# A change to a kernel

A Trainium2 kernel in raw Bass. Each change is traced through the code before it is run; then its result is given, and at the end why.

## The inputs

From the reference program:

~~~python
kernel_name = 'mk_recurrent_d1_jaxref_r4_cfdb0b'
_drawn_inputs = setup_inputs
def setup_inputs(seed: int=0):
    np.random.seed(seed)
    _w = jnp.asarray
    def _L0_attn_setup():
        import jax, jax.numpy as jnp
        import numpy as np
        B, T, D, H = (4, 512, 256, 16)
        HD = D // H
        def l2_norm(x, eps=1e-12):
            return x / jnp.maximum(jnp.linalg.norm(x, axis=-1, keepdims=True), eps)
        key = jax.random.key(seed)
        ks = jax.random.split(key, 11)
        std = 0.02
        w = lambda k, shape: jax.random.normal(k, shape, jnp.float32) * std
        return dict(x=jax.random.normal(ks[0], (B, T, D), jnp.float32), Wq=w(ks[1], (D, D)), Wk=w(ks[2], (D, D)), Wv=w(ks[3], (D, D)), Wgamma=w(ks[4], (D, H)), Wf1=w(ks[5], (D, HD)), Wf2=w(ks[6], (HD, D)), Wog1=w(ks[7], (D, HD)), Wog2=w(ks[8], (HD, D)), norm_w=jnp.ones((D,), jnp.float32), Wo=w(ks[9], (D, D)))
    _L0_attn_in = _L0_attn_setup()
    def _L0_ffn_setup():
        import jax, jax.numpy as jnp
        import numpy as np
        B, S, D = (2, 512, 256)
        E, K, DFF = (8, 2, 4 * 256)
        EPS_GATE = 1e-08
        EPS_LN = 1e-05
        key = jax.random.key(seed)
        ks = jax.random.split(key, 4)
        scaled = lambda k, shape, fan: jax.random.normal(k, shape, jnp.float32) / np.sqrt(fan).astype(np.float32)
        return {'x': jax.random.normal(ks[0], (B, S, D), jnp.float32), 'Wg': scaled(ks[1], (D, E), D), 'bg': jnp.zeros((E,), jnp.float32), 'W1': scaled(ks[2], (E, D, DFF), D), 'b1': jnp.zeros((E, DFF), jnp.float32), 'W2': scaled(ks[3], (E, DFF, D), DFF), 'b2': jnp.zeros((E, D), jnp.float32), 'gamma': jnp.ones((D,), jnp.float32), 'beta': jnp.zeros((D,), jnp.float32)}
    _L0_ffn_in = _L0_ffn_setup()
    _d = {'L0_attn_x': _L0_attn_in['x'], 'L0_attn_Wq': _L0_attn_in['Wq'], 'L0_attn_Wk': _L0_attn_in['Wk'], 'L0_attn_Wv': _L0_attn_in['Wv'], 'L0_attn_Wgamma': _L0_attn_in['Wgamma'], 'L0_attn_Wf1': _L0_attn_in['Wf1'], 'L0_attn_Wf2': _L0_attn_in['Wf2'], 'L0_attn_Wog1': _L0_attn_in['Wog1'], 'L0_attn_Wog2': _L0_attn_in['Wog2'], 'L0_attn_norm_w': _L0_attn_in['norm_w'], 'L0_attn_Wo': _L0_attn_in['Wo'], 'L0_ffn_Wg': _L0_ffn_in['Wg'], 'L0_ffn_bg': _L0_ffn_in['bg'], 'L0_ffn_W1': _L0_ffn_in['W1'], 'L0_ffn_b1': _L0_ffn_in['b1'], 'L0_ffn_W2': _L0_ffn_in['W2'], 'L0_ffn_b2': _L0_ffn_in['b2'], 'L0_ffn_gamma': _L0_ffn_in['gamma'], 'L0_ffn_beta': _L0_ffn_in['beta']}
    _x0 = _d['L0_attn_x']
    _d['L0_attn_x'] = jax.random.normal(jax.random.fold_in(jax.random.key(seed), 1), (8, 512, 256), dtype=_x0.dtype)
    del _x0
    return _d
def setup_inputs(seed=0):
    import zlib
    import numpy as np
    out = dict(_drawn_inputs(seed))
    spreads = {'L0_attn_norm_w': (1.0, 0.2),
     'L0_ffn_bg': (0.0, 0.1),
     'L0_ffn_b1': (0.0, 0.365),
     'L0_ffn_b2': (0.0, 0.1),
     'L0_ffn_gamma': (1.0, 0.2),
     'L0_ffn_beta': (0.0, 0.404)}
    factors = {'L0_attn_Wgamma': 8.0,
     'L0_attn_Wf1': 8.0,
     'L0_attn_Wf2': 8.0,
     'L0_attn_Wog1': 8.0,
     'L0_attn_Wog2': 8.0}
    for name, (base, spread) in spreads.items():
        noise = np.random.default_rng([zlib.crc32(name.encode()), seed]).standard_normal(out[name].shape)
        drawn = base * np.exp(spread * noise) if base else spread * noise
        out[name] = jnp.asarray(drawn.astype(out[name].dtype))
    for name, factor in factors.items():
        out[name] = (out[name] * factor).astype(out[name].dtype)
    return out
~~~

## The kernel

This version passes the check below. Parts that the changes do not touch are left out, as marked.

~~~python
from contextlib import ExitStack
import concourse.bass as bass
from concourse import mybir
F32 = mybir.dt.float32
ALU = mybir.AluOpType
ACT = mybir.ActivationFunctionType
AX = mybir.AxisListType
P = 128
B, T, D = 8, 512, 256
H, HD = 16, 16
E, DFF = 8, 1024
KC = D // P
FC = DFF // P
NT = B * T // P
NTB = T // P
REC = 5 * HD
A_, F_, K_, Q_, V_ = (HD * n for n in range(5))
MT = 256
MH = MT // P
NM = (2 * B * T - E) // MT + E
RING = 16
NP = RING // 2
NCH = T // RING
ROW = HD + 1
PREP = 8
CHAIN = 10
EPS = 1e-5
ZR = 3
ZP = NM * MT // NT // ZR
RS = 4
OB = 6
SL = 4
FR = 16
XW = D + 1
HEAD = 4
WOVEN = NCH - 4
LAG = 5
STATS = ((0, 4), (4, 8), (8, 16), (16, 24), (24, 32))
NORMS = tuple((q, q + 4) for q in range(0, NT - 4, 4)) + ((NT - 4, NT - 1), (NT - 1, NT))
GM = 8
def build(nc, x, wq, wk, wv, wgamma, wf1, wf2, wog1, wog2, norm_w, wo,
          wg, bg, w1, b1, w2, b2, gamma, beta, out):
    ctx = ExitStack()
    with ctx:
        def sb(name, shape):
            return ctx.enter_context(nc.sbuf_tensor(name, shape, F32))
        def ps(name, shape):
            return ctx.enter_context(nc.psum_tensor(name, shape, F32))
        def sem(name):
            return ctx.enter_context(nc.semaphore(name))
        rec_d = nc.dram_tensor("rec_d", [NCH, RING, B, H, REC], F32, kind="Internal").ap()
        xs_d = nc.dram_tensor("xs_d", [NM * MT, XW], F32, kind="Internal").ap()
        y_d = nc.dram_tensor("y_d", [NM * MT, D], F32, kind="Internal").ap()
        og_d = nc.dram_tensor("og_d", [NT, P, D], F32, kind="Internal").ap()
        o_d = nc.dram_tensor("o_d", [NCH, RING, B, D], F32, kind="Internal").ap()
        x_acc = sb("x_acc", [P, NT, XW])
        ident = sb("ident", [P, P])
        tri = sb("tri", [P, P])
        ones = sb("ones", [P, P])
        zero = sb("zero", [ZP, ZR * XW])
# ... lines 61 to 66 left out
        wts = sb("wts", [P, 2 * 2 * KC * DFF])
# ... lines 68 to 71 left out
        b1_sb = sb("b1_sb", [P, E * FC])
        b2_sb = sb("b2_sb", [1, E, D])
        bg_bc = sb("bg_bc", [P, E])
        gam_bc = sb("gam_bc", [P, D])
        bet_bc = sb("bet_bc", [P, D])
        stats = sb("stats", [P, NT, 6])
        nmean = sb("nmean", [P, NT])
        var = sb("var", [P, NT])
        rstd = sb("rstd", [P, NT])
        shift = sb("shift", [P, NT])
        lt = sb("lt", [P, 3, GM])
        neghalf = sb("neghalf", [P, NT])
        logits = sb("logits", [P, NT, E])
        gw = sb("gw", [P, 5, NT, E])
# ... lines 86 to 102 left out
        xg = [work[:, o2 + n * MH * XW:o2 + (n + 1) * MH * XW].rearrange("p (s d) -> p s d", s=MH) for n in range(2)]
        o3 = o2 + 2 * MH * XW
        ysb = [work[:, o3 + n * MH * D:o3 + (n + 1) * MH * D].rearrange("p (s d) -> p s d", s=MH) for n in range(2)]
# ... lines 106 to 114 left out
        etab = ctx.enter_context(nc.sbuf_tensor("etab", [P, NM], mybir.dt.int32))
        slot = sb("slot", [P, NT, 2])
        idx = ctx.enter_context(nc.sbuf_tensor("idx", [P, 2 * NT], mybir.dt.uint32))
        ysum = sb("ysum", [P, NT])
        ynm = sb("ynm", [P, NT])
        ysq = sb("ysq", [P, NT])
        yrs = sb("yrs", [P, NT])
        ysh = sb("ysh", [P, NT])
        junk = sb("junk", [P, 2, D])
        szg = sb("szg", [P, SL, D])
        rbh = sb("rbh", [P, 2, RING, REC])
        state = sb("state", [P, 2, HD, HD])
        decayed = sb("decayed", [P, HD, HD])
# ... lines 128 to 134 left out
        psA = [ps(f"psA{n}", [P, 512]) for n in range(2)]
        psB = [ps(f"psB{n}", [P, 512]) for n in range(2)]
        psF = [ps(f"psF{n}", [P, 512]) for n in range(2)]
        psT = [ps(f"psT{n}", [P, 512]) for n in range(2)]
# ... lines 139 to 147 left out
        s_c = sem("s_c")
        s_pool0 = sem("s_pool0")
# ... lines 150 to 186 left out
        s_zero = sem("s_zero")
        s_gate1 = sem("s_gate1")
        s_idx = sem("s_idx")
# ... lines 190 to 194 left out
        s_xg = [sem(f"s_xg{n}") for n in range(2)]
        s_xgT = sem("s_xgT")
        s_xgs = sem("s_xgs")
        s_yd = [sem(f"s_yd{n}") for n in range(2)]
        s_h = sem("s_h")
        s_hb = sem("s_hb")
        s_y = sem("s_y")
        s_ys = sem("s_ys")
        s_first = [sem(f"s_first{n}") for n in range(2)]
        s_both = [sem(f"s_both{n}") for n in range(2)]
        s_sum = sem("s_sum")
        s_ynm = sem("s_ynm")
        s_sq = sem("s_sq")
        s_yp = sem("s_yp")
        s_yr = sem("s_yr")
        s_yn = sem("s_yn")
        s_zm = sem("s_zm")
        s_z = sem("s_z")
        s_sz = sem("s_sz")
        s_g2 = sem("s_g2")
        s_rb = [sem(f"s_rb{n}") for n in range(2)]
        s_prep = sem("s_prep")
# ... lines 217 to 241 left out
        o_r = o_d.rearrange("n t b d -> n b t d")
        xs_z = xs_d.rearrange("(n p r) d -> n p (r d)", p=ZP, r=ZR)
        xs_v = xs_d.rearrange("(t s p) d -> t p s d", s=MH, p=P)
        y_v = y_d.rearrange("(t s p) d -> t p s d", s=MH, p=P)
        w1_v = w1.rearrange("e (c p) n -> e p c n", p=P)
        w2_v = w2.rearrange("e (m p) n -> e p m n", p=P)
        N_W, N_C = 10, 7
        block = ctx.enter_context(nc.Block())
        def per_tile(eng, step, s=2):
            for n in range(s):
                step(n, n, True, False)
            with eng.Fori(1, NT // s - 1) as turn:
                for u in range(s):
                    step(turn * s + u, u, False, False)
            for n in range(NT - s, NT):
                step(n, n % s, False, True)
        @block.sync
        def _(sp):
            def load_x(g):
                for n in range(*STATS[g]):
                    sp.dma_start(x_acc[:, n, 0:D], x_v[n]).then_inc(s_x[g], 16)
            load_x(0)
            for n, w in enumerate((wf1, wog1)):
# ... lines 265 to 267 left out
            for w, lo, hi in ((wv, 0, D), (wgamma, D, D + H), (wg, D + H, D + H + E)):
                sp.dma_start(w_vgg[:, :, lo:hi], w.rearrange("(c p) n -> p c n", p=P)).then_inc(s_w, 16)
            sp.wait_ge(s_pool0, 1)
            for n, w in enumerate((wf2, wog2)):
                sp.dma_start(w_up[n * HD:(n + 1) * HD, n * D:(n + 1) * D], w).then_inc(s_w, 16)
            sp.dma_start(bg_bc[:, :], bg.partition_broadcast(P)).then_inc(s_w, 16)
            for g in range(1, len(STATS)):
                load_x(g)
            sp.dma_start(wo_sb[:, :, :], wo.rearrange("(c p) n -> p c n", p=P)).then_inc(s_c, 16)
            for c in range(KC):
                sp.dma_start(nw[:, c:c + 1], norm_w.rearrange("(p a) -> p a", a=1)[c * P:(c + 1) * P]).then_inc(s_c, 16)
            sp.dma_start(b1_rows[:, :], b1.rearrange("e (m p) -> (e m) p", p=P)).then_inc(s_c, 16)
            sp.dma_start(b2_sb[:, :, :], b2.rearrange("(a e) n -> a e n", a=1)).then_inc(s_c, 16)
            sp.dma_start(gam_bc[:, :], gamma.partition_broadcast(P)).then_inc(s_c, 16)
            sp.dma_start(bet_bc[:, :], beta.partition_broadcast(P)).then_inc(s_c, 16)
            sp.wait_ge(s_pool0, 2)
            def spill(n):
                u4 = n % RS
                sp.wait_ge(s_og, n + 1)
                sp.dma_start(og_d[n], ogs[:, u4, :]).then_inc(s_ogd[u4], 16)
                sp.wait_ge(s_rec, n + 1)
                sp.wait_ge(s_f, n + 1)
                sp.wait_ge(s_v, n + 1)
                sp.dma_start(rec_w[n], rec[:, u4, :, :].rearrange("p h c -> p (h c)")).then_inc(s_recd[u4], 16)
            def load_chunk(c, u):
                sp.dma_start(rbh[:, u, :, :], rec_r[c]).then_inc(s_rb[u], 16)
            def store_chunk(c):
                sp.dma_start(o_w[c], obh[:, c % OB, :, :]).then_inc(s_od[c % OB], 16)
            def next_chunk(c):
                sp.wait_ge(s_o, (c + 1) * NP)
                sp.wait_ge(s_recd[(c + 2) % RS], 16 * ((c + 2) // RS + 1))
                load_chunk(c + 2, c % 2)
            for n in range(NT):
                spill(n)
                if n < 2:
                    sp.wait_ge(s_recd[n % RS], 16)
                    load_chunk(n, n)
                sp.dma_start(xs_z[n], zero[:, :]).then_inc(s_zero, 16)
                done, at = divmod(n - HEAD + 1, NP)
                if at == 0 and done > 0:
                    next_chunk(done - 1)
# ... lines 309 to 311 left out
                next_chunk(c)
                store_chunk(c)
            for u in range(2):
                sp.wait_ge(s_yd[u], 16 * ((NM + 1 - u) // 2))
            for u in range(RS):
                sp.wait_ge(s_ogd[u], 16 * (NT // RS))
            def fetch(n):
                sp.wait_ge(s_od[n % OB], 16 * (n // OB + 1))
                if n >= FR:
                    sp.wait_ge(s_oT, n - FR + 1)
                if n >= SL:
                    sp.wait_ge(s_mul, n - SL + 1)
                sp.dma_start(f_on[:, n % FR, :], o_r[n]).then_inc(s_fl[n % SL], 16)
                sp.dma_start(fog[:, n % SL, :], og_d[n]).then_inc(s_fl[n % SL], 16)
            def fetch_x(n):
                if n >= SL:
                    sp.wait_ge(s_out[n % SL], 16 * (n // SL))
                sp.dma_start(fx[:, n % SL, :], x_v[n]).then_inc(s_xl[n % SL], 16)
            def store(n):
                sp.wait_ge(s_res, n + 1)
                sp.dma_start(out_v[n], fx[:, n % SL, :]).then_inc(s_out[n % SL], 16)
            for n in range(2):
                fetch(n)
# ... lines 335 to 354 left out
            for u in range(SL):
                sp.wait_ge(s_out[u], 16 * (NT // SL))
        @block.gpsimd
        def _(pool):
            pool.memset(w_up[:, :], 0.0).then_inc(s_pool0, 1)
            pool.memset(zero[:, :], 0.0).then_inc(s_pool0, 1)
            pool.memset(ident[:, :], 0.0).then_inc(s_id, 1)
            pool.memset(tri[:, :], 1.0).then_inc(s_id, 1)
            pool.memset(ones[:, :], 1.0).then_inc(s_id, 1)
            pool.memset(neghalf[:, :], -0.5).then_inc(s_id, 1)
            for row, first, step in ((down8, E, -1), (thr, 0, MT), (tidx, 0, 1)):
                pool.iota(row[:, :], [[step, row.shape[1]]], base=first, channel_multiplier=0,
                          allow_small_or_imprecise_dtypes=True).then_inc(s_id, 1)
            pool.wait_ge(s_id, 7)
            pool.affine_select(out=ident[:, :], in_=ident[:, :], compare_op=ALU.not_equal, fill=1.0,
                               base=0, pattern=[[-1, P]], channel_multiplier=1).then_inc(s_id, 1)
            pool.affine_select(out=tri[:, :], in_=tri[:, :], compare_op=ALU.is_gt, fill=0.0,
                               base=0, pattern=[[1, P]], channel_multiplier=-1).then_inc(s_id, 1)
            def scales(g):
                lo, hi = STATS[g]
                pool.wait_ge(s_var, g + 1)
                pool.tensor_tensor(rstd[:, lo:hi], var[:, lo:hi], neghalf[:, lo:hi], ALU.pow).then_inc(s_pr, 1)
                pool.wait_ge(s_pr, g + 1)
                pool.tensor_tensor(shift[:, lo:hi], nmean[:, lo:hi], rstd[:, lo:hi], ALU.mult).then_inc(s_rstd, hi - lo)
            def factors(n, u, first, last):
                pool.wait_ge(s_f2, n + 1)
                pool.wait_ge(s_gam, n + 1)
                pool.tensor_tensor(f2[:, u, :].rearrange("p (h c) -> p h c", h=H), f2[:, u, :].rearrange("p (h c) -> p h c", h=H),
                                   gam[:, u, :].unsqueeze(2).broadcast_to([P, H, HD]), ALU.mult).then_inc(s_fg, 1)
                pool.wait_ge(s_ss, n + 1)
                pool.tensor_scalar(ssm[:, u, :], ss[:, u, :], 1e-24, None, ALU.max).then_inc(s_ssm, 1)
                pool.wait_ge(s_ssm, n + 1)
                if not first:
                    pool.wait_ge(s_kn, n - 1)
                pool.tensor_tensor(rinv[:, u, :], ssm[:, u, :], neghalf[:, 0:H], ALU.pow).then_inc(s_ng, 1)
# ... lines 390 to 393 left out
                scales(n + 2)
            for n in range(3, NT):
                factors(n, n % 2, False, False)
            pool.wait_ge(s_zero, 16 * NT)
            pool.wait_ge(s_slot, 2)
            pool.wait_ge(s_xn, NT)
            pool.wait_ge(s_gate1, 1)
            pool.tensor_copy(idx[:, :], slot[:, :, :].rearrange("p t c -> p (t c)")).then_inc(s_idx, 1)
            pool.wait_ge(s_idx, 1)
            def scatter(n, c):
                pool.indirect_dma_start(xs_d, bass.IndirectOffsetOnAxis(idx[:, 2 * n + c:2 * n + c + 1], 0),
                                        x_acc[:, n, :], None).then_inc(s_sc, 16)
            for n in range(NT):
                scatter(n, 0)
            pool.wait_ge(s_sc, 16 * NT)
            pool.tensor_copy(x_acc[:, :, D], gs[:, 4, :]).then_inc(s_idx, 1)
            pool.wait_ge(s_idx, 2)
            for n in range(NT):
                scatter(n, 1)
            pool.wait_ge(s_sc, 32 * NT)
            for u in range(2):
                pool.wait_ge(s_yd[u], 16 * ((NM + 1 - u) // 2))
            def gather_first(g):
                for n in range(g * GM, (g + 1) * GM):
                    pool.indirect_dma_start(x_acc[:, n, 0:D], None, y_d,
                                            bass.IndirectOffsetOnAxis(idx[:, 2 * n:2 * n + 1], 0)).then_inc(s_first[g % 2], 16)
            def gather_second(g):
                pool.wait_ge(s_first[g % 2], 16 * GM * (g // 2 + 1))
                for n in range(g * GM, (g + 1) * GM):
                    pool.indirect_dma_start(x_acc[:, n, 0:D], None, y_d,
                                            bass.IndirectOffsetOnAxis(idx[:, 2 * n + 1:2 * n + 2], 0),
                                            compute_op=ALU.add).then_inc(s_both[g % 2], 16)
            def spreads(g):
                lo, hi = g * GM, (g + 1) * GM
                pool.wait_ge(s_sq, hi)
                pool.tensor_scalar(ysq[:, lo:hi], ysq[:, lo:hi], 1.0 / D, EPS, ALU.mult, ALU.add).then_inc(s_yp, 1)
                pool.wait_ge(s_yp, 2 * g + 1)
                pool.tensor_tensor(yrs[:, lo:hi], ysq[:, lo:hi], neghalf[:, lo:hi], ALU.pow).then_inc(s_yp, 1)
                pool.wait_ge(s_yp, 2 * g + 2)
                pool.wait_ge(s_ynm, g + 1)
                pool.tensor_tensor(ysh[:, lo:hi], ynm[:, lo:hi], yrs[:, lo:hi], ALU.mult).then_inc(s_yr, 1)
            def affine(n):
                pool.wait_ge(s_yn, n + 1)
                pool.tensor_tensor(x_acc[:, n, 0:D], x_acc[:, n, 0:D], gam_bc[:, :], ALU.mult).then_inc(s_zm, 1)
                pool.wait_ge(s_zm, n + 1)
                pool.tensor_tensor(x_acc[:, n, 0:D], x_acc[:, n, 0:D], bet_bc[:, :], ALU.add).then_inc(s_z, 1)
            def gate(n):
                pool.wait_ge(s_sz, n + 1)
                pool.tensor_tensor(x_acc[:, n, 0:D], x_acc[:, n, 0:D], szg[:, n % SL, :], ALU.mult).then_inc(s_g2, 1)
            pool.wait_ge(s_c, 16 * N_C)
            gather_first(0)
            gather_first(1)
            gather_second(0)
            spreads(0)
            for g in range(NT // GM):
                if g + 1 < NT // GM:
                    gather_second(g + 1)
                if g + 2 < NT // GM:
                    gather_first(g + 2)
                for n in range(g * GM, (g + 1) * GM):
                    affine(n)
                    if n % GM >= 2:
                        gate(n - 2)
                if g + 1 < NT // GM:
                    spreads(g + 1)
                for n in range((g + 1) * GM - 2, (g + 1) * GM):
                    gate(n)
            def out_scales(q):
                lo, hi = NORMS[q]
                pool.wait_ge(s_fv, q + 1)
                pool.tensor_tensor(rstd[:, lo:hi], var[:, lo:hi], neghalf[:, lo:hi], ALU.pow).then_inc(s_fp, 1)
                pool.wait_ge(s_fp, q + 1)
                pool.tensor_tensor(shift[:, lo:hi], nmean[:, lo:hi], rstd[:, lo:hi], ALU.mult).then_inc(s_fr, hi - lo)
            def sum_up(n):
                pool.wait_ge(s_xl[n % SL], 16 * (n // SL + 1))
                pool.wait_ge(s_sgm, n + 1)
                pool.tensor_tensor(fx[:, n % SL, :], fx[:, n % SL, :], f_sg[:, n % SL, :], ALU.add).then_inc(s_res, 1)
            for s in range((NCH - WOVEN) * NP):
                for q, (lo, hi) in enumerate(NORMS):
# ... lines 473 to 481 left out
        def _(act):
            def normal(n):
                act.wait_ge(s_rstd, n + 1)
                act.activation(x_acc[:, n, 0:D], x_acc[:, n, 0:D], ACT.Identity, bias=shift[:, bass.ds(n, 1)],
                               scale=rstd[:, bass.ds(n, 1)]).then_inc(s_xn, 1)
            def turned(n, u, first):
                act.wait_ge(s_T, n + 1)
                if not first:
                    act.wait_ge(s_L, n - 1)
                    act.wait_ge(s_Bp, n - 1)
                act.activation(xTs[u][:, :, :], psT[u][:, 0:D].rearrange("p (c t) -> p c t", c=KC), ACT.Copy)\
                    .then_inc(s_xTs, 1)
            def heads(row):
                return row.rearrange("p (h c) -> p h c", h=H)
# ... lines 496 to 545 left out
            def expert_of(t):
                return act.value_load(etab[0:1, bass.ds(t, 1)], min_val=0, max_val=E - 1)
            def load_w1(e, v):
                act.dma_start(w1_sb[v][:, :, :], w1_v[e]).then_inc(s_w1d[v], 16)
            def load_w2(e, v):
                act.dma_start(w2_sb[v][:, :, :], w2_v[e]).then_inc(s_w2d[v], 16)
            def load_rows(t, v):
                act.dma_start(xg[v][:, :, :], xs_v[t]).then_inc(s_xg[v], 16)
            def turn_rows(t, v):
                act.wait_ge(s_xgT, t + 1)
                act.activation(xgT[:, :, :], psT[v][:, :].rearrange("p (c t) -> p c t", c=KC), ACT.Copy).then_inc(s_xgs, 1)
            def expert_tile(t, v, first, last):
                e = act.value_load(etab[0:1, bass.ds(t, 1)], min_val=0, max_val=E - 1)
                for m in range(FC):
                    act.wait_ge(s_h, t * FC + (m + 1))
                    act.activation(hT[:, m, :], ph[m % 4][:, 0:MT], ACT.Gelu,
                                   bias=b1_sb[:, bass.ds(e * FC + m, 1)]).then_inc(s_hb, 1)
                if last == 0:
                    later = expert_of(t + 2)
                    load_w1(later, v)
                if last < 2:
                    turn_rows(t + 1, 1 - v)
                for q in range(MH):
                    act.wait_ge(s_y, t * MH + (q + 1))
                    if not first:
                        act.wait_ge(s_yd[v], (t // 2) * 16)
                    act.activation(ysb[v][:, q, :], psF[q][:, 0:D], ACT.Copy, scale=xg[v][:, q, D:D + 1]).then_inc(s_ys, 1)
                if last == 0:
                    load_w2(later, v)
                act.wait_ge(s_ys, t * MH + (MH + 2))
                if last == 0:
                    load_rows(t + 2, v)
                act.dma_start(y_v[t], ysb[v][:, :, :]).then_inc(s_yd[v], 16)
            for t in range(2):
                e = expert_of(t)
                load_w1(e, t)
# ... lines 582 to 590 left out
                    expert_tile(tp * 2 + v, v, False, 0)
            for t in range(NM - 3, NM):
                expert_tile(t, t % 2, False, max(0, t - (NM - 3)))
            def moments(g):
                lo, hi = g * GM, (g + 1) * GM
                act.wait_ge(s_both[g % 2], 16 * GM * (g // 2 + 1))
                for n in range(lo, hi):
                    if n >= 2:
                        act.wait_ge(s_sum, n - 1)
                    if g > 0:
                        act.wait_ge(s_sq, lo)
                    act.activation(junk[:, n % 2, :], x_acc[:, n, 0:D], ACT.Copy, accum_out=ysum[:, n:n + 1]).then_inc(s_sum, 1)
                act.wait_ge(s_sum, hi)
                act.activation(ynm[:, lo:hi], ysum[:, lo:hi], ACT.Copy, scale=-1.0 / D).then_inc(s_ynm, 1)
                act.wait_ge(s_ynm, g + 1)
                for n in range(lo, hi):
                    if n >= 2:
                        act.wait_ge(s_sq, n - 1)
                    act.activation(junk[:, n % 2, :], x_acc[:, n, 0:D], ACT.Square, bias=ynm[:, n:n + 1],
                                   accum_out=ysq[:, n:n + 1]).then_inc(s_sq, 1)
            moments(0)
            for g in range(NT // GM):
                act.wait_ge(s_yr, g + 1)
                for n in range(g * GM, (g + 1) * GM):
                    act.activation(x_acc[:, n, 0:D], x_acc[:, n, 0:D], ACT.Identity, bias=ysh[:, n:n + 1],
                                   scale=yrs[:, n:n + 1]).then_inc(s_yn, 1)
                if g + 1 < NT // GM:
                    moments(g + 1)
                for n in range(g * GM, (g + 1) * GM):
                    act.wait_ge(s_z, n + 1)
                    if n >= SL:
                        act.wait_ge(s_g2, n - SL + 1)
                    act.activation(szg[:, n % SL, :], x_acc[:, n, 0:D], ACT.Sigmoid).then_inc(s_sz, 1)
            for n in range(NT):
                act.wait_ge(s_fr, n + 1)
                act.activation(f_on[:, n % FR, :], f_on[:, n % FR, :], ACT.Identity, bias=shift[:, n:n + 1],
                               scale=rstd[:, n:n + 1]).then_inc(s_on, 1)
                act.wait_ge(s_oT, n + 1)
                if n >= 2:
# ... lines 630 to 633 left out
        def _(pe):
            def turn(n, u, first):
                pe.wait_ge(s_xn, n + 1)
                if not first:
                    pe.wait_ge(s_t1, n - 1)
                for c in range(KC):
                    mm = pe.transpose(psT[u][:, c * P:(c + 1) * P], x_acc[:, n, c * P:(c + 1) * P], ident[:, :])
                mm.then_inc(s_T, 1)
# ... lines 642 to 679 left out
            def turn_rows(t, v, nth):
                pe.wait_ge(s_xg[v], nth * 16 + 16)
                for c in range(KC):
                    for q in range(MH):
                        mm = pe.transpose(psT[v][:, c * MT + q * P:c * MT + (q + 1) * P],
                                          xg[v][:, q, c * P:(c + 1) * P], ident[:, :])
                mm.then_inc(s_xgT, 1)
            def expert_tile(t, v, nth, last):
                pe.wait_ge(s_w1d[v], nth * 16 + 16)
                pe.wait_ge(s_w2d[v], nth * 16 + 16)
                pe.wait_ge(s_xgs, t + 1)
                for m in range(FC):
                    pe.wait_ge(s_hb, t * FC + (m + 1))
                    for c in range(KC):
                        mm = pe.matmul(ph[m % 4][:, 0:MT], w1_sb[v][:, c, m * P:(m + 1) * P], xgT[:, c, :],
                                       start=(c == 0), stop=(c == KC - 1))
                    mm.then_inc(s_h, 1)
                if not last:
                    turn_rows(t + 1, 1 - v, nth + v)
                e = pe.value_load(etab[0:1, bass.ds(t, 1)], min_val=0, max_val=E - 1)
                for q in range(MH):
                    pe.wait_ge(s_ys, t * MH + (q + 1))
                    for m in range(FC):
                        if q == 0:
                            pe.wait_ge(s_hb, t * FC + (m + 5))
                        pe.matmul(psF[q][:, 0:D], hT[:, m, q * P:(q + 1) * P], w2_sb[v][:, m, :],
                                  start=(m == 0), stop=False)
                    pe.matmul(psF[q][:, 0:D], ones[0:1, :], b2_flat[:, bass.ds(e * D, D)], start=False, stop=True)\
                        .then_inc(s_y, 1)
            turn_rows(0, 0, 0)
            with pe.Fori(0, (NM - 1) // 2) as tp:
                for v in range(2):
                    expert_tile(tp * 2 + v, v, tp, False)
            expert_tile(NM - 1, 0, (NM - 1) // 2, True)
            for n in range(NT):
                v = n % 2
                pe.wait_ge(s_on, n + 1)
                if n >= 2:
                    pe.wait_ge(s_oTs, n - 1)
                for c in range(KC):
                    mm = pe.transpose(psT[v][:, c * P:(c + 1) * P], f_on[:, n % FR, c * P:(c + 1) * P], ident[:, :])
                mm.then_inc(s_oT, 1)
                pe.wait_ge(s_oTs, n + 1)
                if n >= 2:
                    pe.wait_ge(s_sgm, n - 1)
                for c in range(KC):
                    mm = pe.matmul(psA[v][:, 0:D], oTs[v][:, c, :], wo_sb[:, c, :], start=(c == 0), stop=(c == KC - 1))
                mm.then_inc(s_s, 1)
        @block.vector
        def _(dve):
# ... lines 730 to 744 left out
            def in_stats(g):
                lo, hi = STATS[g]
                dve.wait_ge(s_x[g], 16 * (hi - lo))
                for n in range(lo, hi):
                    dve.bn_stats(stats[:, n, :], x_acc[:, n, 0:D]).then_inc(s_st, 1)
                dve.wait_ge(s_st, hi)
                spread(lo, hi, s_stc, 6 * g)
                dve.tensor_scalar(var[:, lo:hi], lt[:, 2, 0:hi - lo], 1.0 / D, EPS, ALU.mult, ALU.add).then_inc(s_var, 1)
            def heads(row):
                return row.rearrange("p (h c) -> p h c", h=H)
            def sides(row):
                return row.rearrange("p (s h c) -> p h s c", s=2, h=H)
            def silu(n):
                u, u4 = n % 2, n % RS
                dve.wait_ge(s_sg, n + 1)
                if n >= RS:
                    dve.wait_ge(s_recd[u4], (n // RS) * 16)
                dve.tensor_tensor(rec[:, u4, :, K_:K_ + 2 * HD].rearrange("p h (s c) -> p h s c", s=2), sides(psA[u][:, :]),
                                  sides(sg[:, u, :]), ALU.mult).then_inc(s_kq, 1)
            def square_sums(n):
                u = n % 2
                dve.wait_ge(s_v, n + 1)
                dve.tensor_tensor(logits[:, n, :], psB[u][:, D + H:D + H + E], bg_bc[:, :], ALU.add).then_inc(s_lg, 1)
                dve.wait_ge(s_ksq, n + 1)
                if n >= 2:
                    dve.wait_ge(s_ssm, n - 1)
                dve.tensor_reduce(ss[:, u, :], heads(ksq), AX.X, ALU.add).then_inc(s_ss, 1)
            def scale_k(n):
                u, u4 = n % 2, n % RS
                dve.wait_ge(s_ng, n + 1)
                dve.tensor_tensor(rec[:, u4, :, K_:K_ + HD], rec[:, u4, :, K_:K_ + HD],
                                  rinv[:, u, :].unsqueeze(2).broadcast_to([P, H, HD]), ALU.mult).then_inc(s_kn, 1)
            def scale_a(n):
                u, u4 = n % 2, n % RS
                dve.wait_ge(s_kn, n + 1)
                dve.wait_ge(s_fg, n + 1)
                dve.scalar_tensor_tensor(out=rec[:, u4, :, A_:A_ + HD], in0=rec[:, u4, :, K_:K_ + HD], scalar=-1.0,
                                         in1=heads(f2[:, u, :]), op0=ALU.mult, op1=ALU.mult).then_inc(s_rec, 1)
            def route():
                wide = [P, NT, E]
                def over_e(v):
                    return gs[:, v, :].unsqueeze(2).broadcast_to(wide)
                rank = down8[:, :].unsqueeze(1).broadcast_to(wide)
                done = [0]
                def link(ins):
                    ins.then_inc(s_dG, 1)
                    done[0] += 1
                    dve.wait_ge(s_dG, done[0])
# ... lines 793 to 801 left out
                def largest(values, top, at, mask):
                    link(dve.tensor_reduce(gs[:, top, :], values, AX.X, ALU.max))
                    link(dve.tensor_tensor(mask, values, over_e(top), ALU.is_equal))
                    link(dve.tensor_tensor(mask, mask, rank, ALU.mult))
                    link(dve.tensor_reduce(gs[:, at, :], mask, AX.X, ALU.max))
                    link(dve.tensor_tensor(mask, rank, over_e(at), ALU.is_equal))
# ... lines 808 to 839 left out
            def gate_o(n):
                dve.wait_ge(s_fl[n % SL], 32 * (n // SL + 1))
                dve.tensor_tensor(f_on[:, n % FR, :], f_on[:, n % FR, :], fog[:, n % SL, :], ALU.mult).then_inc(s_mul, 1)
            def out_stats(n):
                dve.wait_ge(s_mul, n + 1)
                dve.bn_stats(stats[:, n, :], f_on[:, n % FR, :]).then_inc(s_fb, 1)
            def out_spread(q):
                lo, hi = NORMS[q]
                dve.wait_ge(s_fb, hi)
                spread(lo, hi, s_fs, 6 * q)
                dve.tensor_scalar(var[:, lo:hi], lt[:, 2, 0:hi - lo], 1.0 / D, EPS, ALU.mult, ALU.add).then_inc(s_fv, 1)
            def gated(n):
                dve.wait_ge(s_s, n + 1)
                dve.wait_ge(s_g2, n + 1)
                if n >= SL:
                    dve.wait_ge(s_res, n - SL + 1)
                dve.tensor_tensor(f_sg[:, n % SL, :], psA[n % 2][:, 0:D], x_acc[:, n, 0:D], ALU.mult).then_inc(s_sgm, 1)
# ... lines 857 to 872 left out
            def over_k(row):
                return row.unsqueeze(2).broadcast_to([P, HD, HD])
            def over_v(row):
                return row.unsqueeze(1).broadcast_to([P, HD, HD])
            def read_second(g, n, par, u):
                dve.tensor_tensor(prod_q[:, 1 - par, 1, :, 0:HD], state[:, par, :, :], over_v(rbh[:, u, 2 * n + 1, Q_:Q_ + HD]),
                                  ALU.mult).then_inc(s_q2, 1)
            def output(g, n, par, v):
                dve.wait_ge(s_q2, g)
                dve.tensor_reduce(obh[:, v, 2 * n:2 * n + 2, :], prod_q[:, 1 - par, :, :, :], AX.X, ALU.add).then_inc(s_o, 1)
# ... lines 883 to 930 left out
            def chunk(c, u, slots=None, outs=None):
                dve.wait_ge(s_rb[u], c // 2 * 16 + 16)
                prepare(c, u)
                for n in range(NP):
                    before = (n - 1, u) if n else (NP - 1, 1 - u)
                    if slots is not None and slots + n == NT + 1:
                        route()
                    two_steps(c * NP + n, n, u, before if c or n else None,
                              (s_od[c % OB], c // OB * 16) if n == 1 and c >= OB else None,
                              slots + n if slots is not None and slots + n <= NT else None,
                              outs + n if outs is not None else None)
# ... lines 942 to 967 left out
_INS = ['L0_attn_x', 'L0_attn_Wq', 'L0_attn_Wk', 'L0_attn_Wv', 'L0_attn_Wgamma', 'L0_attn_Wf1', 'L0_attn_Wf2',
        'L0_attn_Wog1', 'L0_attn_Wog2', 'L0_attn_norm_w', 'L0_attn_Wo', 'L0_ffn_Wg', 'L0_ffn_bg', 'L0_ffn_W1',
        'L0_ffn_b1', 'L0_ffn_W2', 'L0_ffn_b2', 'L0_ffn_gamma', 'L0_ffn_beta']
_OUTS = [((B, T, D), 'float32')]
def kernel(**inputs):
# ... lines 973 to 978 left out
    for name in _INS:
        a = _np.ascontiguousarray(inputs[name])
        arrays[f"in_{name}_dram"] = a
        args.append(nc.dram_tensor(f"in_{name}_dram", a.shape, _mybir.dt.from_np(a.dtype), kind="ExternalInput").ap())
    for i, (shape, dtype) in enumerate(_OUTS):
        dt = _mybir.dt.from_np(_np.dtype(dtype))
        args.append(nc.dram_tensor(f"out_{i}_dram", shape, dt, kind="ExternalOutput").ap())
# ... lines 986 to 990 left out
~~~

## The check

Each version is built for the chip and then run in the instruction-level simulator with its race detector on. The run must end, and the outputs must be finite and agree with the reference within bounds. A version can fail by a data race, a semaphore race, a deadlock, NaN or inf, wrong values, a read of memory that it has not written, or a refusal by the build. The simulator fills memory that was never written with NaN and refuses most reads of bytes that still belong to an earlier tile.

## Change 1, to the kernel above

~~~diff
--- before.py
+++ after.py
@@ -26,18 +26,20 @@
 CHAIN = 10
 EPS = 1e-5
 ZR = 3
-ZP = NM * MT // NT // ZR
+ZP = P
+ZN = NM * MT // (ZP * ZR)
 RS = 4
 OB = 6
 SL = 4
 FR = 16
-XW = D + 1
+XW = D + 2
 HEAD = 4
 WOVEN = NCH - 4
 LAG = 5
 STATS = ((0, 4), (4, 8), (8, 16), (16, 24), (24, 32))
 NORMS = tuple((q, q + 4) for q in range(0, NT - 4, 4)) + ((NT - 4, NT - 1), (NT - 1, NT))
-GM = 8
+GM = 4
+YR = 3
 def build(nc, x, wq, wk, wv, wgamma, wf1, wf2, wog1, wog2, norm_w, wo,
           wg, bg, w1, b1, w2, b2, gamma, beta, out):
     ctx = ExitStack()
@@ -50,7 +52,7 @@
             return ctx.enter_context(nc.semaphore(name))
         rec_d = nc.dram_tensor("rec_d", [NCH, RING, B, H, REC], F32, kind="Internal").ap()
         xs_d = nc.dram_tensor("xs_d", [NM * MT, XW], F32, kind="Internal").ap()
-        y_d = nc.dram_tensor("y_d", [NM * MT, D], F32, kind="Internal").ap()
+        y_d = nc.dram_tensor("y_d", [2 * NT * P + ZP * ZR, D], F32, kind="Internal").ap()
         og_d = nc.dram_tensor("og_d", [NT, P, D], F32, kind="Internal").ap()
         o_d = nc.dram_tensor("o_d", [NCH, RING, B, D], F32, kind="Internal").ap()
         x_acc = sb("x_acc", [P, NT, XW])
@@ -72,14 +74,13 @@
         b1_sb = sb("b1_sb", [P, E * FC])
         b2_sb = sb("b2_sb", [1, E, D])
         bg_bc = sb("bg_bc", [P, E])
-        gam_bc = sb("gam_bc", [P, D])
-        bet_bc = sb("bet_bc", [P, D])
+        gb = sb("gb", [P, 2, KC])
         stats = sb("stats", [P, NT, 6])
         nmean = sb("nmean", [P, NT])
         var = sb("var", [P, NT])
         rstd = sb("rstd", [P, NT])
         shift = sb("shift", [P, NT])
-        lt = sb("lt", [P, 3, GM])
+        lt = sb("lt", [P, 3, 8])
         neghalf = sb("neghalf", [P, NT])
         logits = sb("logits", [P, NT, E])
         gw = sb("gw", [P, 5, NT, E])
@@ -115,13 +116,17 @@
         etab = ctx.enter_context(nc.sbuf_tensor("etab", [P, NM], mybir.dt.int32))
         slot = sb("slot", [P, NT, 2])
         idx = ctx.enter_context(nc.sbuf_tensor("idx", [P, 2 * NT], mybir.dt.uint32))
+        ids = ctx.enter_context(nc.sbuf_tensor("ids", [P, 2, MH], mybir.dt.uint32))
         ysum = sb("ysum", [P, NT])
         ynm = sb("ynm", [P, NT])
         ysq = sb("ysq", [P, NT])
         yrs = sb("yrs", [P, NT])
         ysh = sb("ysh", [P, NT])
         junk = sb("junk", [P, 2, D])
-        szg = sb("szg", [P, SL, D])
+        gT = sb("gT", [P, 2, KC, P])
+        o4 = YR * 2 * GM * D
+        yab = wts[:, 0:o4].rearrange("p (r c g d) -> p r c g d", r=YR, c=2, g=GM)
+        yn = wts[:, o4:o4 + 2 * GM * D].rearrange("p (u d) -> p u d", u=2 * GM)
         rbh = sb("rbh", [P, 2, RING, REC])
         state = sb("state", [P, 2, HD, HD])
         decayed = sb("decayed", [P, HD, HD])
@@ -200,17 +205,18 @@
         s_hb = sem("s_hb")
         s_y = sem("s_y")
         s_ys = sem("s_ys")
-        s_first = [sem(f"s_first{n}") for n in range(2)]
-        s_both = [sem(f"s_both{n}") for n in range(2)]
         s_sum = sem("s_sum")
         s_ynm = sem("s_ynm")
         s_sq = sem("s_sq")
         s_yp = sem("s_yp")
         s_yr = sem("s_yr")
         s_yn = sem("s_yn")
-        s_zm = sem("s_zm")
-        s_z = sem("s_z")
-        s_sz = sem("s_sz")
+        s_ids = sem("s_ids")
+        s_yl = [sem(f"s_yl{n}") for n in range(YR)]
+        s_yab = sem("s_yab")
+        s_yT = sem("s_yT")
+        s_gT = sem("s_gT")
+        s_gB = sem("s_gB")
         s_g2 = sem("s_g2")
         s_rb = [sem(f"s_rb{n}") for n in range(2)]
         s_prep = sem("s_prep")
@@ -242,10 +248,10 @@
         o_r = o_d.rearrange("n t b d -> n b t d")
         xs_z = xs_d.rearrange("(n p r) d -> n p (r d)", p=ZP, r=ZR)
         xs_v = xs_d.rearrange("(t s p) d -> t p s d", s=MH, p=P)
-        y_v = y_d.rearrange("(t s p) d -> t p s d", s=MH, p=P)
+        y_v = y_d[0:2 * NT * P, :].rearrange("(c g n p) d -> c g p n d", c=2, n=GM, p=P)
         w1_v = w1.rearrange("e (c p) n -> e p c n", p=P)
         w2_v = w2.rearrange("e (m p) n -> e p m n", p=P)
-        N_W, N_C = 10, 7
+        N_W, N_C = 10, 9
         block = ctx.enter_context(nc.Block())
         def per_tile(eng, step, s=2):
             for n in range(s):
@@ -278,9 +284,10 @@
                 sp.dma_start(nw[:, c:c + 1], norm_w.rearrange("(p a) -> p a", a=1)[c * P:(c + 1) * P]).then_inc(s_c, 16)
             sp.dma_start(b1_rows[:, :], b1.rearrange("e (m p) -> (e m) p", p=P)).then_inc(s_c, 16)
             sp.dma_start(b2_sb[:, :, :], b2.rearrange("(a e) n -> a e n", a=1)).then_inc(s_c, 16)
-            sp.dma_start(gam_bc[:, :], gamma.partition_broadcast(P)).then_inc(s_c, 16)
-            sp.dma_start(bet_bc[:, :], beta.partition_broadcast(P)).then_inc(s_c, 16)
-            sp.wait_ge(s_pool0, 2)
+            for v, vec in enumerate((gamma, beta)):
+                for c in range(KC):
+                    sp.dma_start(gb[:, v, c:c + 1], vec.rearrange("(p a) -> p a", a=1)[c * P:(c + 1) * P]).then_inc(s_c, 16)
+            sp.wait_ge(s_pool0, 4)
             def spill(n):
                 u4 = n % RS
                 sp.wait_ge(s_og, n + 1)
@@ -302,7 +309,8 @@
                 if n < 2:
                     sp.wait_ge(s_recd[n % RS], 16)
                     load_chunk(n, n)
-                sp.dma_start(xs_z[n], zero[:, :]).then_inc(s_zero, 16)
+                if n < ZN:
+                    sp.dma_start(xs_z[n], zero[:, :]).then_inc(s_zero, 16)
                 done, at = divmod(n - HEAD + 1, NP)
                 if at == 0 and done > 0:
                     next_chunk(done - 1)
@@ -312,7 +320,7 @@
                 next_chunk(c)
                 store_chunk(c)
             for u in range(2):
-                sp.wait_ge(s_yd[u], 16 * ((NM + 1 - u) // 2))
+                sp.wait_ge(s_yd[u], 16 * MH * ((NM + 1 - u) // 2))
             for u in range(RS):
                 sp.wait_ge(s_ogd[u], 16 * (NT // RS))
             def fetch(n):
@@ -358,6 +366,11 @@
         def _(pool):
             pool.memset(w_up[:, :], 0.0).then_inc(s_pool0, 1)
             pool.memset(zero[:, :], 0.0).then_inc(s_pool0, 1)
+            pool.iota(x_acc[:, :, D + 1], [[P, NT]], base=0, channel_multiplier=1,
+                      allow_small_or_imprecise_dtypes=True).then_inc(s_pool0, 1)
+            pool.wait_ge(s_pool0, 3)
+            pool.iota(zero[:, :].rearrange("p (r d) -> p r d", r=ZR)[:, :, D + 1], [[1, ZR]], base=2 * NT * P,
+                      channel_multiplier=ZR, allow_small_or_imprecise_dtypes=True).then_inc(s_pool0, 1)
             pool.memset(ident[:, :], 0.0).then_inc(s_id, 1)
             pool.memset(tri[:, :], 1.0).then_inc(s_id, 1)
             pool.memset(ones[:, :], 1.0).then_inc(s_id, 1)
@@ -394,7 +407,7 @@
                 scales(n + 2)
             for n in range(3, NT):
                 factors(n, n % 2, False, False)
-            pool.wait_ge(s_zero, 16 * NT)
+            pool.wait_ge(s_zero, 16 * ZN)
             pool.wait_ge(s_slot, 2)
             pool.wait_ge(s_xn, NT)
             pool.wait_ge(s_gate1, 1)
@@ -407,22 +420,24 @@
                 scatter(n, 0)
             pool.wait_ge(s_sc, 16 * NT)
             pool.tensor_copy(x_acc[:, :, D], gs[:, 4, :]).then_inc(s_idx, 1)
-            pool.wait_ge(s_idx, 2)
+            pool.tensor_scalar(x_acc[:, :, D + 1], x_acc[:, :, D + 1], float(NT * P), None, ALU.add).then_inc(s_idx, 1)
+            pool.wait_ge(s_idx, 3)
             for n in range(NT):
                 scatter(n, 1)
             pool.wait_ge(s_sc, 32 * NT)
-            for u in range(2):
-                pool.wait_ge(s_yd[u], 16 * ((NM + 1 - u) // 2))
-            def gather_first(g):
-                for n in range(g * GM, (g + 1) * GM):
-                    pool.indirect_dma_start(x_acc[:, n, 0:D], None, y_d,
-                                            bass.IndirectOffsetOnAxis(idx[:, 2 * n:2 * n + 1], 0)).then_inc(s_first[g % 2], 16)
-            def gather_second(g):
-                pool.wait_ge(s_first[g % 2], 16 * GM * (g // 2 + 1))
-                for n in range(g * GM, (g + 1) * GM):
-                    pool.indirect_dma_start(x_acc[:, n, 0:D], None, y_d,
-                                            bass.IndirectOffsetOnAxis(idx[:, 2 * n + 1:2 * n + 2], 0),
-                                            compute_op=ALU.add).then_inc(s_both[g % 2], 16)
+            def land(t):
+                v = t % 2
+                pool.wait_ge(s_xg[v], 16 * (t // 2 + 1))
+                if t >= 2:
+                    pool.wait_ge(s_yd[v], 16 * MH * (t // 2))
+                pool.tensor_copy(ids[:, v, :], xg[v][:, :, D + 1]).then_inc(s_ids, 1)
+                pool.wait_ge(s_ids, t + 1)
+                for q in range(MH):
+                    pool.wait_ge(s_ys, t * MH + (q + 3))
+                    pool.indirect_dma_start(y_d, bass.IndirectOffsetOnAxis(ids[:, v, q:q + 1], 0),
+                                            ysb[v][:, q, :], None).then_inc(s_yd[v], 16)
+            for t in range(NM):
+                land(t)
             def spreads(g):
                 lo, hi = g * GM, (g + 1) * GM
                 pool.wait_ge(s_sq, hi)
@@ -432,32 +447,8 @@
                 pool.wait_ge(s_yp, 2 * g + 2)
                 pool.wait_ge(s_ynm, g + 1)
                 pool.tensor_tensor(ysh[:, lo:hi], ynm[:, lo:hi], yrs[:, lo:hi], ALU.mult).then_inc(s_yr, 1)
-            def affine(n):
-                pool.wait_ge(s_yn, n + 1)
-                pool.tensor_tensor(x_acc[:, n, 0:D], x_acc[:, n, 0:D], gam_bc[:, :], ALU.mult).then_inc(s_zm, 1)
-                pool.wait_ge(s_zm, n + 1)
-                pool.tensor_tensor(x_acc[:, n, 0:D], x_acc[:, n, 0:D], bet_bc[:, :], ALU.add).then_inc(s_z, 1)
-            def gate(n):
-                pool.wait_ge(s_sz, n + 1)
-                pool.tensor_tensor(x_acc[:, n, 0:D], x_acc[:, n, 0:D], szg[:, n % SL, :], ALU.mult).then_inc(s_g2, 1)
-            pool.wait_ge(s_c, 16 * N_C)
-            gather_first(0)
-            gather_first(1)
-            gather_second(0)
-            spreads(0)
             for g in range(NT // GM):
-                if g + 1 < NT // GM:
-                    gather_second(g + 1)
-                if g + 2 < NT // GM:
-                    gather_first(g + 2)
-                for n in range(g * GM, (g + 1) * GM):
-                    affine(n)
-                    if n % GM >= 2:
-                        gate(n - 2)
-                if g + 1 < NT // GM:
-                    spreads(g + 1)
-                for n in range((g + 1) * GM - 2, (g + 1) * GM):
-                    gate(n)
+                spreads(g)
             def out_scales(q):
                 lo, hi = NORMS[q]
                 pool.wait_ge(s_fv, q + 1)
@@ -568,14 +559,14 @@
                 for q in range(MH):
                     act.wait_ge(s_y, t * MH + (q + 1))
                     if not first:
-                        act.wait_ge(s_yd[v], (t // 2) * 16)
+                        act.wait_ge(s_yd[v], (t // 2) * (16 * MH))
                     act.activation(ysb[v][:, q, :], psF[q][:, 0:D], ACT.Copy, scale=xg[v][:, q, D:D + 1]).then_inc(s_ys, 1)
                 if last == 0:
                     load_w2(later, v)
-                act.wait_ge(s_ys, t * MH + (MH + 2))
                 if last == 0:
+                    act.wait_ge(s_ys, t * MH + (MH + 2))
+                    act.wait_ge(s_ids, t + 1)
                     load_rows(t + 2, v)
-                act.dma_start(y_v[t], ysb[v][:, :, :]).then_inc(s_yd[v], 16)
             for t in range(2):
                 e = expert_of(t)
                 load_w1(e, t)
@@ -591,36 +582,59 @@
                     expert_tile(tp * 2 + v, v, False, 0)
             for t in range(NM - 3, NM):
                 expert_tile(t, t % 2, False, max(0, t - (NM - 3)))
+            for u in range(2):
+                act.wait_ge(s_yd[u], 16 * MH * ((NM + 1 - u) // 2))
+            def load_y(g):
+                for c in range(2):
+                    act.dma_start(yab[:, g % YR, c, :, :], y_v[c, g]).then_inc(s_yl[g % YR], 16)
+            def summed(n):
+                bank = (psB, psF)[n // GM % 2][n % GM // 2]
+                return bank[:, n % 2 * D:(n % 2 + 1) * D]
             def moments(g):
                 lo, hi = g * GM, (g + 1) * GM
-                act.wait_ge(s_both[g % 2], 16 * GM * (g // 2 + 1))
                 for n in range(lo, hi):
+                    act.wait_ge(s_yab, n + 1)
                     if n >= 2:
                         act.wait_ge(s_sum, n - 1)
                     if g > 0:
                         act.wait_ge(s_sq, lo)
-                    act.activation(junk[:, n % 2, :], x_acc[:, n, 0:D], ACT.Copy, accum_out=ysum[:, n:n + 1]).then_inc(s_sum, 1)
+                    act.activation(junk[:, n % 2, :], summed(n), ACT.Copy, accum_out=ysum[:, n:n + 1]).then_inc(s_sum, 1)
                 act.wait_ge(s_sum, hi)
                 act.activation(ynm[:, lo:hi], ysum[:, lo:hi], ACT.Copy, scale=-1.0 / D).then_inc(s_ynm, 1)
                 act.wait_ge(s_ynm, g + 1)
                 for n in range(lo, hi):
                     if n >= 2:
                         act.wait_ge(s_sq, n - 1)
-                    act.activation(junk[:, n % 2, :], x_acc[:, n, 0:D], ACT.Square, bias=ynm[:, n:n + 1],
+                    act.activation(junk[:, n % 2, :], summed(n), ACT.Square, bias=ynm[:, n:n + 1],
                                    accum_out=ysq[:, n:n + 1]).then_inc(s_sq, 1)
+            def turned_back(n):
+                act.wait_ge(s_gB, n + 1)
+                act.activation(x_acc[:, n, 0:D], psT[n % 2][:, D:2 * D], ACT.Copy).then_inc(s_g2, 1)
+            for g in range(YR):
+                load_y(g)
             moments(0)
             for g in range(NT // GM):
                 act.wait_ge(s_yr, g + 1)
                 for n in range(g * GM, (g + 1) * GM):
-                    act.activation(x_acc[:, n, 0:D], x_acc[:, n, 0:D], ACT.Identity, bias=ysh[:, n:n + 1],
+                    if n >= 2 * GM:
+                        act.wait_ge(s_yT, n - 2 * GM + 1)
+                    act.activation(yn[:, n % (2 * GM), :], summed(n), ACT.Identity, bias=ysh[:, n:n + 1],
                                    scale=yrs[:, n:n + 1]).then_inc(s_yn, 1)
+                if g + YR < NT // GM:
+                    act.wait_ge(s_yab, (g + 1) * GM)
+                    load_y(g + YR)
                 if g + 1 < NT // GM:
                     moments(g + 1)
                 for n in range(g * GM, (g + 1) * GM):
-                    act.wait_ge(s_z, n + 1)
-                    if n >= SL:
-                        act.wait_ge(s_g2, n - SL + 1)
-                    act.activation(szg[:, n % SL, :], x_acc[:, n, 0:D], ACT.Sigmoid).then_inc(s_sz, 1)
+                    act.wait_ge(s_yT, n + 1)
+                    if n >= 2:
+                        act.wait_ge(s_gB, n - 1)
+                    for c in range(KC):
+                        act.activation(gT[:, n % 2, c, :], psT[n % 2][:, c * P:(c + 1) * P], ACT.Silu,
+                                       bias=gb[:, 1, c:c + 1], scale=gb[:, 0, c:c + 1]).then_inc(s_gT, 1)
+                    if n > 0:
+                        turned_back(n - 1)
+            turned_back(NT - 1)
             for n in range(NT):
                 act.wait_ge(s_fr, n + 1)
                 act.activation(f_on[:, n % FR, :], f_on[:, n % FR, :], ACT.Identity, bias=shift[:, n:n + 1],
@@ -711,6 +725,38 @@
                 for v in range(2):
                     expert_tile(tp * 2 + v, v, tp, False)
             expert_tile(NM - 1, 0, (NM - 1) // 2, True)
+            def add_experts(g):
+                pe.wait_ge(s_yl[g % YR], 32 * (g // YR + 1))
+                if g >= 2:
+                    pe.wait_ge(s_yn, (g - 1) * GM)
+                for n in range(g * GM, (g + 1) * GM):
+                    bank = (psB, psF)[g % 2][n % GM // 2]
+                    for c in range(2):
+                        mm = pe.matmul(bank[:, n % 2 * D:(n % 2 + 1) * D], ident[:, :], yab[:, g % YR, c, n % GM, :],
+                                       start=(c == 0), stop=(c == 1))
+                    mm.then_inc(s_yab, 1)
+            def turn_back(n):
+                pe.wait_ge(s_gT, KC * (n + 1))
+                if n >= 2:
+                    pe.wait_ge(s_g2, n - 1)
+                for c in range(KC):
+                    mm = pe.transpose(psT[n % 2][:, D + c * P:D + (c + 1) * P], gT[:, n % 2, c, :], ident[:, :])
+                mm.then_inc(s_gB, 1)
+            add_experts(0)
+            for g in range(NT // GM):
+                if g + 1 < NT // GM:
+                    add_experts(g + 1)
+                for n in range(g * GM, (g + 1) * GM):
+                    pe.wait_ge(s_yn, n + 1)
+                    if n >= 2:
+                        pe.wait_ge(s_gT, KC * (n - 1))
+                    for c in range(KC):
+                        mm = pe.transpose(psT[n % 2][:, c * P:(c + 1) * P], yn[:, n % (2 * GM), c * P:(c + 1) * P], ident[:, :])
+                    mm.then_inc(s_yT, 1)
+                    if n > 0:
+                        turn_back(n - 1)
+            turn_back(NT - 1)
+            pe.wait_ge(s_g2, NT)
             for n in range(NT):
                 v = n % 2
                 pe.wait_ge(s_on, n + 1)
~~~

### Trace

1. Hunks in order.
- Constants: `ZP = P`, `ZN`, `XW = D + 2`, `GM = 4`, `YR = 3`.
- `y_d` gets `2 * NT * P + ZP * ZR` rows.
- `gb` replaces `gam_bc`/`bet_bc`; `lt` gets a literal 8.
- New `ids`, `gT`, and `yab`, `yn` as views of `wts`; `szg` goes.
- Semaphores `s_first`, `s_both`, `s_zm`, `s_z`, `s_sz` go; `s_ids`, `s_yl`, `s_yab`, `s_yT`, `s_gT`, `s_gB` come.
- `y_v` is regrouped, and `N_C` is 9.
- SP: four `gb` loads, `s_pool0` 4, zero fill limited to `ZN`, `s_yd` counts times `MH`.
- Pool: two iotas, the `D + 1` column update, `land` in place of the gathers, and affine and gate removed.
- ACT: `y_v` store removed, `load_y`, `moments` from PSUM, `Silu`, `turned_back`.
- PE: `add_experts`, transposes into `psT`, `turn_back`.

2. Shapes. NT = 32 and NM = 8184 // 256 + 8 = 39, so there are 9984 slots. ZN = 9984 / 384 = 26 exactly, and SP's 32 trips issue 26 fills, matching `16 * ZN`. `wts` has 8192 elements per partition; o4 = 3·2·4·256 = 6144, and `yn` adds 2048, ending at 8192. Both views fit. The literal 8 in `lt` holds the widest STATS group of 8.

3. Token ids. `x_acc[:, n, D + 1]` is n·128 + p; the second half adds 4096 after `s_sc` reaches 16·32, so the first scatters have read it. `s_idx` now counts 1 + 2 = 3, as awaited. Padding ids run from 8192 to 8192 + 383 = 8575, inside 8576 rows. Zero's iota waits `s_pool0` 3, and SP waits 4. All integers are exact in fp32.

4. Constants' load count. `wo`, two `nw`, b1 and b2 give five, and four `gb` loads give nine, equal to `N_C`. Pool's `s_c` wait left together with its readers. ACT's own wait before reading `gb` lies in left-out lines and is not guessed at.

5. `land(t)`. For t = 0 it waits `s_xg[0]` 16, writes `ids[:, 0]`, then waits `s_ys` 3 and 4. ACT's old `t * MH + (MH + 2)` shows an offset of two in that count, so these mean q = 0 and q = 1 are evacuated. At t = 2 it waits `s_yd[0]` 32, the two scatters of tile 0. At t = 38 it needs 16·2·19 = 608. ACT reloads `xg` only after `s_ids` t + 1 and both `s_ys`. The ring of `ids` and `ysb` closes.

6. Can two scatters hit one dump row? Inside one DMA, 128 successive slots modulo 384 are distinct, so the skill's duplicate-index warning is met. Across DMAs, block k and block k + 3 share dump rows: tile t, q = 0 against tile t + 1, q = 1. `land(t + 1)` waits only for `s_yd` of the other parity, hence tile t - 1. If trailing tiles are all padding, both write the same unused rows with no completion wait between them. It depends on routing, so it stays a possible conflict. The rows are never loaded back, since `y_v` takes only the first 8192.

7. Reuse of `wts`. ACT waits both `s_yd` at 16·2·20 = 640 and 16·2·19 = 608 before `load_y`. Every scatter follows `s_ys`, which follows the second-layer matmul, which follows the first-layer reads. The weights are dead by then. `yab` slot g % 3 is reloaded after `s_yab` (g + 1)·4, its last PE read. This place is clean.

8. `add_experts(0)` on PSUM. Bank choice is `(psB, psF)[g % 2][n % GM // 2]`, and the half is `n % 2 * D`. Tile 0 goes to `psB[0][:, 0:256]`, tile 1 to `psB[0][:, 256:512]`, tiles 2 and 3 to `psB[1]`. Each is 512 fp32 wide, so two tiles fill one 2 KiB bank. The second tile's `start` clears the bank's bits, yet the first half's sum is already complete, so values hold.

9. May ACT read the first half while PE writes the second? PE does `mm.then_inc(s_yab, 1)` after tile 0 and goes directly to tile 1's two matmuls; within the group there is no wait. ACT in `moments(0)` does `act.wait_ge(s_yab, n + 1)`, that is 1 for n = 0, then activates on `summed(0)` = `psB[0][:, 0:256]`. Tile 1's matmuls write the same bank, all four quadrants, and only the next `s_yab` increment, to 2, would mark their end. ACT does not wait for 2 before its first read. Nothing orders these accesses, and on time they meet: the increment releases ACT just as PE streams the next matmul. The Trainium skill's PSUM page says TensorE writing and ScalarE reading one bank × quadrant together raise a collision even at disjoint columns.

10. Middle and last groups. For g = 4, PE waits `s_yn` 12, freeing the banks of group 2. Tile 16 then gives `s_yab` 17 while tile 17 writes the other half of the same bank. The pattern repeats through tiles 30 and 31. The ACT waits on `s_sum` and `s_sq` order ACT against itself, not PE.

11. `psT`. `T(n)` writes columns 0:256 of `psT[n % 2]`, waiting `s_yn` n + 1 and `s_gT` 2(n - 1). `turned_back(n - 2)` reads columns 256:512 of the same bank after `s_gB` n - 1. For n = 2, PE issues `turn_back(0)`, then T(2) with `s_yn` already at 4 and `s_gT` at 2, while ACT may be in `turned_back(0)`. No `s_g2` wait stands before T(2); that wait is only in `turn_back(2)`. This is a second same-bank overlap.

12. Does the order deadlock? ACT's `moments(g + 1)` needs `s_yab` for g + 1; PE runs that before transposing g, and its `s_yn` need is for group g - 1, already past. `turned_back(n - 1)` follows gT(n), and PE's `turn_back(n - 1)` follows T(n). The chain advances through `turn_back(NT - 1)`.

13. Operands. Transposes are fp32 into PSUM, `Silu` takes `[P, 1]` bias and scale with features on partitions after the transpose, and Pool touches no PSUM in the new code. These are legal by the printed lines.

14. Weighing. The `psB[0]` overlap at tile 0 and tile 1 is unordered on every schedule and overlaps in practice. The `psT` overlap comes later, and the dump-row conflict hinges on routing. The arithmetic and the counts hold, so the forecast is a PSUM bank conflict, reported as a data race.

Verdict before the run: it fails with a data race (chance of passing: 12 in 100).

### Result

The version failed with a data race.

~~~text
RaceCondition: Single-core race (core 0)
WRITE(y_d) without proper synchronization with prior op WRITE(y_d) that updates s_yd1 to 592, but this WRITE only waited on s_yd1 >= 576. Both are SDMA packets (numbered per (queue, engine) ring, over the whole run, in the order their producers registered them): prior is packet #138 on SWDGE queue 0 (qPoolDynamic) engine 0; current is packet #141 on SWDGE queue 0 (qPoolDynamic) engine 0: same ring (engine 0), but no packet from #138 up to (not including) #141 carries DMB or WB, and a bit on the later packet itself orders nothing before it. Remedy: DMB or WB on the earlier packet (or one betwee [cut]
Prior Instruction I-1667 :  PL DMACopy out=[dt.float32@y_d_set:[[256, 8576], [1, 256]]] in=[dt.float32@work_set+3592:[[8192, 128], [1, 256]], dt.uint32@ids_set+2:[[4, 128], [1, 1]], R[Pool_last_index_1665]] queue=qPoolDynamic mode=Copy oob_is_err=True cce_op=AluOpType.bypass single_packet=False ant_dge_precooked=False  update:S[s_yd1]+=16
Current Instruction I-1683 :  PL DMACopy out=[dt.float32@y_d_set:[[256, 8576], [1, 256]]] in=[dt.float32@work_set+3336:[[8192, 128], [1, 256]], dt.uint32@ids_set+1:[[4, 128], [1, 1]], R[Pool_last_index_1681]] queue=qPoolDynamic mode=Copy oob_is_err=True cce_op=AluOpType.bypass single_packet=False ant_dge_precooked=False  update:S[s_yd0]+=16
~~~

## Trying a fix

Step 6 found it. The prior write, bringing `s_yd1` to 592, is tile 37, q = 0, block 74; the current one, on `s_yd0`, is tile 38, q = 1, block 77. They share padding ids. The 576 covers only tile 35, and one ring orders no writes.

~~~diff
--- before.py
+++ after.py
@@ -435,4 +435,6 @@
                 for q in range(MH):
                     pool.wait_ge(s_ys, t * MH + (q + 3))
+                    if q == 1 and t > 0:
+                        pool.wait_ge(s_yd[1 - v], 16 * MH * ((t + 1) // 2))
                     pool.indirect_dma_start(y_d, bass.IndirectOffsetOnAxis(ids[:, v, q:q + 1], 0),
                                             ysb[v][:, q, :], None).then_inc(s_yd[v], 16)
~~~

Before q = 1, the new wait covers both scatters of tile t - 1: 32 at t = 1, 608 at t = 38. All awaited DMAs are already issued, so no cycle forms. Later blocks a multiple of three away are covered by the same-parity waits already passed. The remaining risk is the PSUM bank sharing of steps 9 and 11, which runs after this message and would show only if the check tests whole banks. Chance of passing: 70 in 100.

The patched version failed with a data race.

~~~text
PsumBankConflict: PSUM bank conflict (core 0): Activation READ(psB0) and the earlier PE WRITE(psB0) both use PSUM bank 2, partitions 0-31, and nothing orders them: the earlier instruction is PE instruction #1777 and engine Activation is only synchronized with PE instructions through #1775. Two engines may not access one 2048-byte PSUM bank within the same 32-partition quadrant at the same time, reads included and whether or not their bytes overlap (here partitions 0-127 on PE and 0-127 on Activation): the bank is one single-ported RAM per partition and the hardware does not arbitrate. On trn2 the NEFF runs to completion and NRT reports TRAINIUM_NC_ERROR_TYPE_PSUM_COLLISION (NRT_EXEC_COMPLETED_WITH_ERR, code 1004), a colliding read can return corrupted data and a colliding Activation or DVE write is mostly dropped; measured for every pairing of a PE write, an Activation read or write and a DVE read or write in one block, clean across quadrants and across banks. Order the two with a semaphore wait, or put them on different banks. (neuron-cc's scheduler fences such pairs, in a pass conc
~~~

### A second try, on top of the first

The `y_d` race is gone; the PSUM fault it hid now shows. ACT is synchronized through PE #1775, which closes tile 0's sum; #1776 and #1777 are tile 1's two matmuls into the other half of `psB[0]`, bank 2. The change's `act.wait_ge(s_yab, n + 1)` gives 1 for n = 0, so `summed(0)` is read unordered with #1777, as step 9 found. The message is cut after that. ACT must wait for the bank's pair: 2, 2, 4, 4. Step 11 shows the same slip in `psT`: transpose n waits for the `Silu` reads of n - 2, but, unless n is a multiple of 4, not for `turned_back(n - 2)` reading the bank's other half. It has to wait for `s_g2` n - 1. Banks are otherwise reused only after `s_yn`, `s_gT` or the final `s_g2` NT.

~~~diff
--- before.py
+++ after.py
@@ -596,5 +596,5 @@
                 lo, hi = g * GM, (g + 1) * GM
                 for n in range(lo, hi):
-                    act.wait_ge(s_yab, n + 1)
+                    act.wait_ge(s_yab, (n // 2 + 1) * 2)
                     if n >= 2:
                         act.wait_ge(s_sum, n - 1)
@@ -753,4 +753,5 @@
                     if n >= 2:
                         pe.wait_ge(s_gT, KC * (n - 1))
+                        pe.wait_ge(s_g2, n - 1)
                     for c in range(KC):
                         mm = pe.transpose(psT[n % 2][:, c * P:(c + 1) * P], yn[:, n % (2 * GM), c * P:(c + 1) * P], ident[:, :])
~~~

Each pair lies inside one group, and PE has no wait between its sums, so ACT's larger count is always reached. Transpose n follows `turn_back(n - 2)` in PE order; `turned_back(n - 2)` needs that and `Silu` n - 1, whose transpose also came earlier, so no cycle forms, group edges included. The `s_yn` wait of `add_experts` is still only for earlier groups. Wrong values or a fault resting on left-out lines remain the risk. Chance of passing: 86 in 100.

The patched version passed the check.

The run confirms that the added waits satisfy the check; the `y_d` wait was run alone and removed the first report, but the two waits of the second try were not run apart, no message ever named `psT`, and the patched version was not run on a chip. The patch cures both faults. It gives up overlap: q = 1 now also waits for the earlier tile's q = 1. "only after `s_yn`, `s_gT` or the final `s_g2` NT" is false: `add_experts(0)` and `add_experts(1)` reuse banks after `s_yl`.

## Why change 1 failed

For `y_d`, the rule is on the Trainium skill's DMA page: a write is not ordered after an earlier DMA's write even on one ring; a wait on the completion semaphore orders them. A ring does keep a later write after an earlier read, so the first try's "one ring orders no writes" holds for a write against an earlier write, not for a write against an earlier read. Before the change each tile stored its own rows through `y_v[t]`, so no two stores shared one. A chip would likely not be harmed by this pair (not run): padding rows have gate 0 from `zero`, so both write zeros, and `y_v` reads only rows below 8192. The wait added for `y_d` therefore supplies an order that the check requires, and likely changes no output.

For `psB`, the rule is on the PSUM page: two engines must be kept apart by bank and quadrant, not by address. Before the change `moments` read `x_acc`, which lies in SBUF.

The trace in hindsight. The forecast of a failure was right. Step 6 found the first reported pair in general form but left it "a possible conflict". Steps 9 and 14 decided the forecast.

Step 14 is false in "the forecast is a PSUM bank conflict, reported as a data race": the first report is write against write on `y_d`. Its ranking missed that ACT waits for both `s_yd` totals, 640 and 608, before `load_y`, so every scatter precedes the `psB` reads.

The second run bore out step 9: the `psB[0]` overlap is unordered, and it showed once the first fault was mended. "Overlaps in practice" was not timed. The `psT` overlap of step 11 holds by the code, though no run reported it. The patched version orders both. Step 4 left ACT's `s_c` wait open.

To carry over. When padding rows of an indirect scatter share a small set of dump rows, work out which DMAs reuse a row and check that a completion wait covers each pair, across semaphores split by parity. Rank such a conflict by where it falls in the run, before faults in later phases.
